# Stacked attention layers over a context, with a feed-forward block

A Trainium2 kernel in Tile, and a series of changes to it. Each change is traced through the code, then its result is given.

The kernel runs several attention layers of a token stream over a context, with a feed-forward block between them, and spills intermediate results to DRAM tiles. Operands of the projection matmuls are split into a high and a low `float32r` part, and the three pairs in `PASSES` are summed in PSUM. Attention units (`Mha`, `Gqa`) go through the stages `load`, `A`, `B`, `C`, `D` and `E` in a pipeline, while generators queued in `fill` supply projections and later-layer inputs between them. Most SBUF tiles rotate over named one-buffer slots and PSUM tiles over eight banks, with each ring's position counted in `used`. Semaphores, slot waits and the order between producers and consumers are generated from the tile accesses.

## The inputs

The reference program's inputs, by name, type and shape:

~~~text
x: float32 [8, 256, 512]
ctx_2048: float32 [8, 256, 512]
mask_BxS2_bf1: bool [8, 256]
mask_Bx1xSxS2_ff0: float32 [8, 1, 256, 256]
L0_xattn_ln1_w: float32 [512]
L0_xattn_ln1_b: float32 [512]
L0_xattn_q_w: float32 [512, 512]
L0_xattn_q_b: float32 [512]
L0_xattn_k_w: float32 [512, 512]
L0_xattn_k_b: float32 [512]
L0_xattn_v_w: float32 [512, 512]
L0_xattn_v_b: float32 [512]
L0_xattn_cproj_w: float32 [512, 512]
L0_xattn_cproj_b: float32 [512]
L0_xattn_ln2_w: float32 [512]
L0_xattn_ln2_b: float32 [512]
L0_xattn_fc_w: float32 [512, 2048]
L0_xattn_fc_b: float32 [2048]
L0_xattn_proj_w: float32 [2048, 512]
L0_xattn_proj_b: float32 [512]
L1_xattn_w_q: float32 [512, 512]
L1_xattn_w_k: float32 [512, 512]
L1_xattn_w_v: float32 [512, 512]
L1_xattn_w_o: float32 [512, 512]
L1_xattn_alpha: float32 []
L2_xattn_Wq: float32 [512, 512]
L2_xattn_bq: float32 [512]
L2_xattn_Wk: float32 [512, 128]
L2_xattn_bk: float32 [128]
L2_xattn_Wv: float32 [512, 128]
L2_xattn_bv: float32 [128]
L2_xattn_Wo: float32 [512, 512]
L2_xattn_bo: float32 [512]
L2_xattn_gamma: float32 [512]
L2_xattn_beta: float32 [512]
L3_xattn_Wq: float32 [512, 512]
L3_xattn_Wk: float32 [512, 512]
L3_xattn_Wv: float32 [512, 512]
L3_xattn_Wo: float32 [512, 512]
L3_xattn_ln_gamma: float32 [512]
L3_xattn_ln_beta: float32 [512]
L3_xattn_gate: float32 [1]
~~~

## The kernel

This version passes the check below. Parts that the changes do not touch are left out, as marked.

~~~python
from contextlib import ExitStack
import concourse.bass as bass
import concourse.tile as tile
from concourse import mybir
from concourse.masks import make_identity
from concourse._compat import with_exitstack
F = mybir.dt.float32
R = mybir.dt.float32r
U8 = mybir.dt.uint8
AF = mybir.ActivationFunctionType
ALU = mybir.AluOpType
AX = mybir.AxisListType
PSUM = bass.MemoryType.PSUM
STAGE = 4
P = 128
D = 512
PASSES = ((0, 0), (0, 1), (1, 0))
MMUS = 1.0 / 2400.0
B0, B0E = 6.2, 9.0
B2, B3 = 13, 5.0
LEAD = 4
N3, NFA = 0, 4
PRIO = 100
EL2 = 18.0
GA, GC = 0.044715, 0.7978845608028654
COLS = [
    ("qb0", 4), ("kb0", 4), ("vb0", 4), ("l1w", 4), ("l1b", 4), ("l2w", 4), ("l2b", 4),
    ("fcb", 16), ("bq2", 4), ("bk2", 1), ("lng", 4), ("lnb", 4),
]
COFF = {}
_o = 0
for _n, _c in COLS:
    COFF[_n] = (_o, _c)
    _o += _c
NCOL = _o
ROWS = ["cproj_b", "proj_b", "bo2", "g2", "b2", "bv2r"]
WORDS = dict(a=2048, b=1024, c=512)
def S(s):
    o = []
    for p in s.split(","):
        k, r = p[0], p[1:].split("-")
        o += [f"{k}{i}" for i in range(int(r[0]), int(r[-1]) + 1)]
    return o
SMALL = dict(sm1=8, st6=4, negm=3, mhl3=3, mhl=2, mx=2, mT=3)
C0_SB = dict(wk="a0-1", wv="a6-7", wq="a8-9", xs="a2-5", x8="a10-11", stg="b0-2", nat="b3-6", vo="b7-8,b11",
             h="b9-10", xt="c0-3", bc="c4-5", m="c6-9")
A0_SB = dict(stack="a12-15", wc="a0-1", w8="a2-5", x8="a10-11", at="a6-7", stg="b3,b4,b6",
             P="b5,b0-2", V="b12,b11", vo="b7", nat="b8,b9", h="b10", hc="c0-3", xt="c4-7", pa="c8-9", bc="c10")
FA_SB = dict(fw="a8-9", pw="a2-3", gs="a4-5", ys="a10-11", stg="b3,b4,b6", hl="c0-3", hr="b7-8", xt="c0-3", x32="c4-7", bc="b9")
FF_SB = dict(fw="a8-9,a12-13", pw="a2-3,a14-15", gs="a4-5,a0-1", ys="a10-11", stg="b3,b4,b12,b1", hl="b10,b5",
             hr="b6,b11,b7,b8", xt="c0-1,c5-7,c9", bc="c10")
L_SB = dict(wq="a12-13", wo="a0-1", ws="a8-9,a2", x8="a4-5,a3", es="a6", cp="a7", at="a10-11", stack="a14-15",
            ks="b0,b1", P="b2,b6,b7", nat="b3,b4", h="b5,b10,b9,b8", am="b11,b12", nd="c0-1,c4", xt="c2", p1="c3",
            bc="c5-7", V="c8,c10,c9")
L3_SB = dict(L_SB, wk="a8-9", wv="a2,a7", x8="a4-5", st5="a3", vo="b3,b4", V="b11,b12",
             xt="c2", x32="c3,c9", pa="c8,c10")
ALLP = list(range(8))
PH_PS = dict(pp=[0, 1, 2], sm=[3, 4], st=[5, 6], av=[7])
# ... lines 59 to 90 left out
):
    nc = tc.nc
    NTOK = x.shape[0]
    NB = NTOK // 256
    NG = NB // 2
    ctx.enter_context(nc.allow_non_contiguous_dma(reason="small strided loads"))
    const = ctx.enter_context(tc.tile_pool(name="const", bufs=1))
    pool = ctx.enter_context(tc.tile_pool(name="slots", bufs=1, reuse_waits="tile"))
    banks = ctx.enter_context(tc.tile_pool(name="banks", bufs=1, space=PSUM, reuse_waits="tile"))
    uid = [0]
    used = {}
    def nm(s):
        uid[0] += 1
        return f"{s}_{uid[0]}"
    class Phase:
        def __init__(self, sb, ps):
            self.sb = {k: S(v) for k, v in sb.items()}
            self.ps = ps
        def _next(self, ring):
            k = tuple(ring)
            used[k] = used.get(k, -1) + 1
            return ring[used[k] % len(ring)]
        def T(self, shape, dt, tag):
            shape = list(shape)
            if tag in SMALL:
                return pool.tile(shape, dt, tag=tag, bufs=SMALL[tag], name=nm(tag))
            s = self._next(self.sb[tag])
            words = WORDS[s[0]]
            t = pool.tile([P, words], dt, tag=s, bufs=1, name=nm(tag))
            n = 1
            for d in shape[1:]:
                n *= d
            assert n <= words, (tag, s, shape)
            t = t[: shape[0], :n]
            if len(shape) > 2:
                names = [f"d{i}" for i in range(1, len(shape))]
                t = t.rearrange(
                    f"p ({' '.join(names)}) -> p {' '.join(names)}", **{k: d for k, d in zip(names[1:], shape[2:])}
                )
            return t
        def T8(self, tag="x8"):
            t = self.T([P, 2, 2, 2, 256], R, tag)
            return [t[:, 0], t[:, 1]]
        def PS(self, tag):
            b = self._next(self.ps[tag])
            return banks.tile([P, D], F, tag=f"bank{b}", bufs=1, name=nm(tag))
    def dram(shape, name):
        return tc.dram_tile(shape, F, name=nm(name))
    def fp(ap):
        return ap.bitcast(F)
    ident = const.tile([P, P], F, name="ident")
    make_identity(nc, ident)
    ones32 = const.tile([P, 32], F, name="ones32")
    nc.gpsimd.memset(ones32, 1.0)
    mhalf = const.tile([P, 4], F, name="mhalf")
    nc.gpsimd.memset(mhalf, -0.5)
    def split(stg, w, scale=None, lo=None):
        lo = lo or nc.gpsimd
        if scale is None:
            nc.scalar.copy(w[:, 0], stg)
            lo.tensor_tensor(w[:, 1], stg, fp(w[:, 0]), ALU.subtract)
        else:
            nc.scalar.activation(w[:, 0], stg, AF.Copy, scale=scale)
            nc.vector.scalar_tensor_tensor(w[:, 1], stg, scale, fp(w[:, 0]), ALU.mult, ALU.subtract)
    def load_w(ph, src, tag, scale=None, lo=None, stag="stg"):
        ws = []
        v = src.rearrange("(i k p) n -> i p k n", k=2, p=P)
        n = src.shape[1]
        for i in range(v.shape[0]):
            stg = ph.T([P, 2, n], F, stag)
            nc.sync.dma_start(out=stg, in_=v[i])
            w = ph.T([P, 2, 2, n], R, tag)
            split(stg, w, scale, lo)
            ws.append(w)
        return ws
    def load_hl(ph, drs, tag):
        ws = []
        for d in drs:
            w = ph.T([P, 2, 2, D], R, tag)
            nc.sync.dma_start(out=fp(w), in_=d)
            ws.append(w)
        return ws
    def sel(ws, j, kc):
        return ws[kc // 2][:, j, kc % 2, :]
    def feat_mm(pt, ws, ft, xs, n=D):
        k = 0
        for kc in range(4):
# ... lines 178 to 186 left out
        return 12 * n * MMUS
    def tok_mm(pt, xs, tt, ws, n=D):
        k = 0
        for kc in range(4):
# ... lines 191 to 200 left out
    def run(gen):
        for _ in gen:
            pass
# ... lines 204 to 217 left out
    class Fillers:
        def __init__(self):
            self.q = []
            self.now = 0.0
            self.acc = 0.0
            self.step = 0
        def add(self, gen, hot=False):
            e = [gen, 0.0]
            if hot:
                self.q.insert(sum(1 for x in self.q if x[2]), e + [True])
            else:
                self.q.append(e + [False])
            return gen
        def tick(self, us, budget):
            self.now += us
            self.acc = min(self.acc + budget, 8.0)
            while self.acc > 0.0 and self.one():
                pass
        def one(self):
            for e in self.q:
                if e[1] <= self.now:
                    self.adv(e)
                    return True
            return False
# ... lines 242 to 252 left out
        def until(self, cond):
            n = 0
            while not cond():
                self.adv(self.q[0])
                n += 1
                assert n < 9000
        def drain(self):
            while self.q:
                if not self.one():
                    self.now = min(e[1] for e in self.q)
# ... lines 263 to 276 left out
    def to_feat(ph, tiles, w=None, b=None, tag="x8"):
        n = len(tiles)
        N = n * P
        m = 4 // n
        xs = ph.T8(tag) if n == 2 else [ph.T([P, 2, 2, N], R, tag) for _ in range(2)]
        for k0 in range(0, 4, m):
# ... lines 283 to 290 left out
            lo = xs[k0 // 2][:, 1, k0 % 2 : k0 % 2 + m, :]
            if w is None:
                nc.scalar.copy(hi, p3)
                nc.vector.tensor_tensor(lo, p3, fp(hi), ALU.subtract)
            else:
                x32 = ph.T([P, m, N], F, "x32" if "x32" in ph.sb else "xt")
                for k in range(m):
                    nc.vector.tensor_scalar(x32[:, k], p3[:, k], col(w, k0 + k), col(b, k0 + k), ALU.mult, ALU.add)
                nc.scalar.copy(hi, x32)
                nc.gpsimd.tensor_tensor(lo, x32, fp(hi), ALU.subtract)
        return xs
    def feat_out(ph, b, xs, wq, qd, biases):
        g, bb = divmod(b, 2)
        for f2 in range(2):
            pt = ph.PS("pp")
            for i in range(2):
                c = feat_mm(pt[:, i * 256 : (i + 1) * 256], wq, 2 * f2 + i, xs, n=256)
            nat = ph.T([P, 2, 2, 256], R, "nat")
            p3 = pt.rearrange("p (i t) -> p i t", i=2)
            if biases is None:
                nc.scalar.copy(nat[:, :, 0, :], p3)
                nc.vector.tensor_tensor(nat[:, :, 1, :], p3, fp(nat[:, :, 0, :]), ALU.subtract)
            else:
                for i in range(2):
                    hi, lo = nat[:, i, 0, :], nat[:, i, 1, :]
                    bias = biases[:, 2 * f2 + i : 2 * f2 + i + 1]
                    nc.scalar.activation(hi, p3[:, i], AF.Identity, bias=bias)
                    nc.vector.scalar_tensor_tensor(lo, p3[:, i], bias, fp(hi), ALU.add, ALU.subtract)
            if qd is q2d:
                d6 = q2d[b][f2].rearrange("i (s r) h t -> s (r h) i t", s=3)
                for s, j in enumerate((0, 1, 0)):
                    nc.sync.dma_start(out=d6[s], in_=fp(nat[:, :, j]))
            else:
                for i in range(2):
                    nc.sync.dma_start(out=qd[g][2 * f2 + i][bb].rearrange("j p t -> p j t"), in_=fp(nat[:, i]))
            yield 2 * c
    class Pair(list):
        def free(self):
            free_h.append(self.slot)
    def load_pair(ph, src, tag="h"):
        if ph.sb[tag][0][0] == "b":
            t = ph.T([P, 2, D], F, tag)
            nc.sync.dma_start(out=t, in_=src)
            return [t[:, 0], t[:, 1]]
        ts = []
        for i in range(2):
            t = ph.T([P, D], F, tag)
            nc.sync.dma_start(out=t, in_=src[:, i])
            ts.append(t)
        return ts
    class Lazy:
        def __init__(self, ph):
            self.ph, self.t = ph, None
        def __getitem__(self, i):
            if self.t is None:
                self.t = self.ph.T8("at")
            return self.t[i]
    free_h = []
    def take_pair(ph, src):
        s = free_h.pop(0)
        t = pool.tile([P, WORDS[s[0]]], F, tag=s, bufs=1, name=nm("h"))[:, : 2 * D].rearrange("p (i d) -> p i d", i=2)
        nc.sync.dma_start(out=t, in_=src)
        r = Pair([t[:, 0], t[:, 1]])
        r.slot = s
        return r
    def nat_d(name):
        return [[dram([2, 2, P, 256], name) for _ in range(4)] for _ in range(NG)]
    xp = x.rearrange("(b i p) d -> b p i d", i=2, p=P)
    cp_ = ctxn.rearrange("(b i p) d -> b p i d", i=2, p=P)
    outp = out.rearrange("(b i p) d -> b p i d", i=2, p=P)
    hd = [dram([P, 2, D], "hd") for _ in range(NB)]
    h1d = [dram([P, 2, D], "h1d") for _ in range(NB)]
    h2d = [dram([P, 2, D], "h2d") for _ in range(NB)]
    k0d, q0d, k3d, q3d = (nat_d(n) for n in ("k0d", "q0d", "k3d", "q3d"))
    v0d = [dram([P, 2, D], "v0d") for _ in range(NB)]
    v3d = [dram([P, 2, D], "v3d") for _ in range(NB)]
    q2d = [[dram([2, 96, 4, 256], "q2d") for _ in range(2)] for _ in range(NB)]
    k2d = [dram([96, 4, 2, 256], "k2d") for _ in range(4)]
    avd = [[dram([P, D], "avd") for _ in range(4)] for _ in range(NB)]
    med = [dram([P, 2, 2, D], "med") for _ in range(2)]
    wkvd = dram([P, 2, 2, D], "wkvd")
    mnd = [dram([P, 2, 2, D], "mnd") for _ in range(2)]
    ph1 = Phase(C0_SB, dict(pp=ALLP))
    def load_ctx(ph, g):
        xs = []
        v = ctxT[:, g * D : (g + 1) * D].rearrange("(i k p) n -> i p k n", k=2, p=P)
        for i in range(2):
            stg = ph.T([P, 2, D], F, "stg")
            nc.sync.dma_start(out=stg, in_=v[i])
            t = ph.T([P, 2, 2, D], R, "xs")
            split(stg, t, None, nc.vector)
            xs.append(t)
        return xs
    wk = load_w(ph1, wk0, "wk")
    xs0 = load_ctx(ph1, 0)
    colst = const.tile([P, NCOL], F, name="colst")
    nc.sync.dma_start(out=colst, in_=cols_in)
    scal = const.tile([P, 2], F, name="scal")
# ... lines 389 to 395 left out
    anyv = const.tile([NB, 1], F, name="anyv")
    nc.vector.tensor_reduce(anyv, mrow, AX.X, ALU.max)
    anyv_d = dram([NB, 1], "anyv_d")
    nc.sync.dma_start(out=anyv_d, in_=anyv)
    anyb = const.tile([P, NB], F, name="anyb")
# ... lines 401 to 405 left out
    def cols(name):
        o, n = COFF[name]
        return colst[:, o : o + n]
    def col(name, i):
        return cols(name)[:, i : i + 1]
    def bcrow(ph, name):
        t = ph.T([P, D], F, "bc")
        i = ROWS.index(name)
        nc.sync.dma_start(out=t, in_=rows_in[i : i + 1, :].to_broadcast([P, D]))
        return t
    SC32 = 1.0 / 32.0**0.5
    qbs = const.tile([P, 4], F, name="qbs")
    nc.vector.tensor_scalar(qbs, cols("qb0"), SC32, None, ALU.mult)
    def values(ph, xs, tts, wv, vd):
        for kt in range(2):
            pt = ph.PS("pp")
            c = tok_mm(pt, xs, tts + kt, wv)
            V = ph.T([P, D], F, "vo")
            nc.scalar.copy(V, pt)
            nc.sync.dma_start(out=vd[:, kt], in_=V)
            yield c
    TR = 8 * 2 * P * MMUS
    class Features:
        def __init__(self, ph, src, w, bias, tag):
            self.__dict__.update(ph=ph, w=w, bias=bias)
            self.hs = load_pair(ph, src, tag)
        def make(self):
            layer_norm_tiles(self.ph, self.hs, 1e-5)
            return to_feat(self.ph, self.hs, self.w, self.bias)
    def kv0(g, xs):
# ... lines 436 to 439 left out
        for ft in range(4):
# ... lines 441 to 443 left out
            nc.vector.scalar_tensor_tensor(k32, pt, col("kb0", ft), mbc, ALU.add, ALU.mult)
            nat = ph1.T([P, 2, 2, 256], R, "nat")
            k3 = k32.rearrange("p (b t) -> p b t", b=2)
            nc.scalar.copy(nat[:, :, 0, :], k3)
            nc.gpsimd.tensor_tensor(nat[:, :, 1, :], k3, fp(nat[:, :, 0, :]), ALU.subtract)
            nc.sync.dma_start(
                out=k0d[g][ft].rearrange("b j p t -> p (b j) t"), in_=fp(nat.rearrange("p b j t -> p (b j) t"))
            )
            yield c
        for bb in range(2):
            yield from values(ph1, xs, 2 * bb, wv, v0d[2 * g + bb])
    wv = load_w(ph1, wv0, "wv")
    run(kv0(0, xs0))
    wq = load_w(ph1, wq0, "wq", scale=SC32)
    fs = [Features(ph1, xp[b], "l1w", "l1b", "h") for b in range(2)]
    xs1 = load_ctx(ph1, 1)
    for b in range(2):
        run(feat_out(ph1, b, fs[b].make(), wq, q0d, qbs))
    run(kv0(1, xs1))
    run(kv0(2, load_ctx(ph1, 2)))
    xs3 = load_ctx(ph1, 3)
    class Ring:
        def __init__(self, ts):
            self.ts = ts
            self.i = -1
        def next(self):
            self.i += 1
            return self.ts[self.i % len(self.ts)]
    def flat(t):
        return fp(t).rearrange("p h t -> p (h t)")
    class Mha:
        NCH = 4
        US = 0.6
        ELAG = 2.0
        def __init__(self, ph, st, b, ft, qd, kd, vbias):
            self.__dict__.update(ph=ph, st=st, b=b, ft=ft, vbias=vbias)
            g, bb = divmod(b, 2)
            self.qv = qd[g][ft][bb].rearrange("j (d h) t -> (j d) (h t)", h=4)
            self.kv = kd[g][ft][bb].rearrange("j (d h) t -> (j d) (h t)", h=4)
        def load(self):
            b = self.b
            self.qs, self.ks = self.st.next(), self.st.next()
            qf, kf = flat(self.qs), flat(self.ks)
            nc.sync.dma_start(out=kf[0:32], in_=self.kv[0:32])
            nc.sync.dma_start(out=kf[32:96], in_=self.kv)
            nc.sync.dma_start(out=qf[0:64], in_=self.qv)
            nc.sync.dma_start(out=qf[64:96], in_=self.qv[0:32])
            nc.sync.dma_start(
                out=fp(self.ks)[96:97], in_=mb0_d[b : b + 1, :].unsqueeze(1).to_broadcast([1, 4, 256])
            )
        def A(self, h):
            ph, qs, ks = self.ph, self.qs, self.ks
            if h == 0:
                self.negm = ph.T([P, 8], F, "negm")
            pt = ph.PS("sm")
            for qt in range(2):
                nc.tensor.matmul(
                    pt[:, qt * 256 : (qt + 1) * 256],
                    lhsT=qs[0:97, h, qt * P : (qt + 1) * P],
                    rhs=ks[0:97, h, :],
                    start=True,
                    stop=True,
                )
            nc.vector.tensor_reduce(
                self.negm[:, 2 * h : 2 * h + 2], pt.rearrange("p (q k) -> p q k", q=2), AX.X, ALU.max, negate=True
            )
            if h == 3:
                m = self.mhl = ph.T([P, 2, 8], R, "mhl3")
                nc.gpsimd.tensor_copy(m[:, 0], self.negm)
                nc.gpsimd.tensor_tensor(m[:, 1], self.negm, fp(m[:, 0]), ALU.subtract)
        def B(self):
            ph = self.ph
            mp = ph.PS("pp")
            nc.tensor.transpose(mp[0:16, 0:P], fp(self.mhl.rearrange("p j c -> p (j c)")), ident)
            mT = ph.T([32, P], R, "mT")[0:16]
            nc.scalar.copy(mT, mp[0:16, 0:P])
            nc.sync.dma_start(out=flat(self.qs)[97:99], in_=fp(mT))
        def C(self, h):
            ph, qs, ks = self.ph, self.qs, self.ks
            if h == 0:
                self.av = ph.PS("av")
            if h % 2 == 0:
                self.prev = self.p if h else None
                self.p = ph.T([P, 2, 2, 256], F, "P")
            pt = ph.PS("st")
            for kt in range(2):
                nc.tensor.matmul(
                    pt[:, kt * 256 : (kt + 1) * 256],
                    lhsT=ks[0:99, h, kt * P : (kt + 1) * P],
                    rhs=qs[0:99, h, :],
                    start=True,
                    stop=True,
                )
            nc.scalar.activation(self.p[:, h % 2].rearrange("p k t -> p (k t)"), pt, AF.Exp)
            if h == 2:
                self.AV(0, self.prev)
        def AV(self, hp, p):
            ph, av = self.ph, self.av
            pa = ph.T([P, 2, 256], F, "pa")
            nc.gpsimd.tensor_tensor(pa, p[:, :, 0, :], p[:, :, 1, :], ALU.add)
            for kt in range(2):
                for hh in range(2):
                    h = 2 * hp + hh
                    nc.tensor.matmul(
                        av[32 * h : 32 * h + 32, 0:256],
                        lhsT=self.V[:, kt, (self.ft * 4 + h) * 32 : (self.ft * 4 + h + 1) * 32],
                        rhs=p[:, hh, kt, :],
                        start=(kt == 0),
                        stop=False,
                        skip_group_check=True,
                    )
            for hh in range(2):
                h = 2 * hp + hh
                nc.tensor.matmul(
                    av[32 * h : 32 * h + 32, 256:512],
                    lhsT=ones32,
                    rhs=pa[:, hh, :],
                    start=False,
                    stop=True,
                    skip_group_check=True,
                )
        def D(self):
            self.AV(1, self.p)
            ph, av, ft = self.ph, self.av, self.ft
            rc = ph.T([P, 2, 256], F, "xt")
            r, o = rc[:, 0], rc[:, 1]
            if self.ph is ph2 and tanh_table[0]:
                nc.vector.reciprocal(r, av[:, 256:512])
            else:
                nc.scalar.activation(r, av[:, 256:512], AF.Ln)
                nc.scalar.activation(r, r, AF.Exp, scale=-1.0)
            nc.vector.tensor_tensor(o, av[:, 0:256], r, ALU.mult)
            hi, lo = self.at[ft // 2][:, 0, ft % 2, :], self.at[ft // 2][:, 1, ft % 2, :]
            if self.vbias is None:
                nc.scalar.copy(hi, o)
                nc.gpsimd.tensor_tensor(lo, o, fp(hi), ALU.subtract)
            else:
                bias = col(self.vbias, ft)
                nc.scalar.activation(hi, o, AF.Identity, bias=bias)
                nc.vector.scalar_tensor_tensor(lo, o, bias, fp(hi), ALU.add, ALU.subtract)
        def E(self):
            pass
# ... lines 586 to 622 left out
    tg = const.tile([P, 1], F, name="tg")
    nc.scalar.activation(tg, scal[:, 1:2], AF.Tanh)
    tc.keep_in_program_order(nc.scalar.preload_act_table_set("natural_log_exp_and_others"))
    def stacks(ph, tag, n):
        o = []
        for _ in range(n):
            t = ph.T([P, 2, 4, 256], R, tag)
            o += [t[:, 0], t[:, 1]]
        return o
    st0 = stacks(ph2, "stack", 4)
    for t in st0:
        nc.gpsimd.memset(fp(t[96:P]), 1.0)
    def proj(ph, b, at, wo, tiles, out_tile):
        for tt in range(2):
            pt = ph.PS("pp")
            c = tok_mm(pt, at, tt, wo)
            out_tile(b, tt, pt, tiles[tt])
            yield c
    def a0_in(b):
        ts = load_pair(ph2, xp[b])
        for t in ts:
            nc.gpsimd.tensor_tensor(t, t, cb, ALU.add)
        return ts
    def a0_out(b, tt, pt, t):
        nc.vector.tensor_tensor(t, pt, t, ALU.add)
        nc.sync.dma_start(out=hd[b][:, tt], in_=t)
        done0[0] += tt
    def fold(ph, wa, wb, dr):
        for jc in range(4):
            pt = ph.PS("pp")
# ... lines 653 to 661 left out
    def l0_x(b):
        return Features(ph2, xp[b], "l1w", "l1b", "hc")
    def l3_x(b):
        return Features(ph2, cp_[b], "lng", "lnb", "hc")
# ... lines 666 to 709 left out
    def a0_before(t):
# ... lines 711 to 716 left out
        if t % 4 == 0:
            fill.until(lambda: done0[0] >= b - 1)
            V = ph2.T([P, 2, D], F, "V")
# ... lines 720 to 723 left out
    def a0_after(t):
        if t % 4 == 1:
            res[t // 4] = a0_in(t // 4)
        if t % 4 == 3:
            fill.add(proj(ph2, t // 4, units0[t].at, wcs["w"], res[t // 4], a0_out), hot=True)
    ph3 = Phase(FF_SB, dict(pp=ALLP))
    class FeedForward:
        def __init__(self):
            self.ph = Phase(FA_SB, PH_PS)
            self.n = 0
            self.fc = 0
            self.w = {}
        def load_h(self, g, tag):
            return load_pair(self.ph, hd[2 * g], tag) + load_pair(self.ph, hd[2 * g + 1], tag)
        def feats(self, hs):
            return to_feat(self.ph, layer_norm_tiles(self.ph, hs, 1e-5), "l2w", "l2b", tag="ys")
        def load(self, n):
            if n < 4 * NG:
                j = n % 4
                self.w[n] = (
                    load_w(self.ph, wfc[:, j * D : (j + 1) * D], "fw", lo=nc.gpsimd),
                    load_w(self.ph, wpr[j * D : (j + 1) * D, :], "pw", lo=nc.vector),
                )
        def start(self):
            self.pb = bcrow(self.ph, "proj_b")
            self.load(0)
            self.ys = self.feats(self.load_h(0, "hl"))
            yield 4 * TR
        def steps(self, m):
            for _ in range(m):
# ... lines 754 to 785 left out
                if more:
                    if self.ph is not ph3:
                        nxt = self.load_h(g + 1, "hl")
                    layer_norm_tiles(self.ph, nxt, 1e-5)
                for tt in range(4):
# ... lines 791 to 793 left out
                    if j == 3:
                        b, i = 2 * g + tt // 2, tt % 2
                        nc.sync.dma_start(out=h1d[b][:, i] if STAGE > 1 else outp[b][:, i], in_=hs[tt])
                    if more and tt == 1:
                        self.ys = to_feat(self.ph, nxt, "l2w", "l2b", tag="ys")
# ... lines 799 to 803 left out
    fill.add(a0_fill())
    pipeline(units0, a0_before, a0_after, lambda t: B0 if 2 <= t < len(units0) else B0E)
    fill.drain()
    ff.ph = ph3
    run(ff.steps((4 * NG if STAGE == 1 else 4 * NG - 1) - ff.n))
    if STAGE == 1:
        return
    ph3.ps = PH_PS
    free_h += S(L_SB["h"])
    ph5, ph6 = Phase(L_SB, PH_PS), Phase(L3_SB, PH_PS)
    bq25 = const.tile([P, 4], F, name="bq25")
    nc.gpsimd.tensor_scalar(bq25, cols("bq2"), 0.25, None, ALU.mult)
    w2od = dram([D, D], "w2od")
    for x_ in range(2):
        nc.sync.dma_start(
            out=w2od.rearrange("(c r x) n -> x c r n", r=16, x=2)[x_],
            in_=w2o.rearrange("(c x r) n -> x c r n", x=2, r=16)[x_],
        )
    zero = ph5.T([96, 2048], F, "ws")
    nc.gpsimd.memset(zero, 0.0)
    for t in k2d:
        nc.sync.dma_start(out=t.rearrange("r f u t -> r (f u t)"), in_=zero)
    class Context:
        def __init__(self, b):
            self.b = b
        def load(self):
            b = self.b
            self.we = load_hl(ph5, med, "ws")
            self.xs = ph5.T8()
            stg = ph5.T([P, 2, 2, 256], F, "nat")
            nc.sync.dma_start(
                out=stg.rearrange("p i k n -> p (i k) n"),
                in_=ctxT[:, b * 256 : (b + 1) * 256].rearrange("(i p) n -> p i n", p=P),
            )
            for i in range(2):
                split(stg[:, i], self.xs[i])
            (w,) = load_hl(ph5, [wkvd], "ws")
            w = w.rearrange("p i s (j k n) -> p (i s) j k n", j=2, k=2)
            self.wk = [w[:, 0], w[:, 1]]
            self.wv = [w[:, 2], w[:, 3]]
        def scores_side(self):
            es = ph5.T([P, 2, 2, 2, 256], R, "es")
            self.es = [es[:, 0], es[:, 1]]
            for i in range(2):
# ... lines 848 to 851 left out
                nc.scalar.copy(self.es[i][:, 0], p3)
                nc.vector.tensor_tensor(self.es[i][:, 1], p3, fp(self.es[i][:, 0]), ALU.subtract)
                yield 2 * c
            self.wn = load_hl(ph5, mnd, "ws")
        def kv(self):
            b, xs = self.b, self.xs
            pt = ph5.PS("pp")
            c = feat_mm(pt, self.wk, 0, xs, n=256)
            nat = ph5.T([P, 2, 2, 256], R, "nat")
            hi, lo = nat[:, 0, 0, :], nat[:, 0, 1, :]
            nc.scalar.activation(hi, pt[:, 0:256], AF.Identity, bias=col("bk2", 0))
            nc.vector.scalar_tensor_tensor(lo, pt[:, 0:256], col("bk2", 0), fp(hi), ALU.add, ALU.subtract)
            for s, j in enumerate((0, 0, 1)):
                for u in range(2):
                    r = 32 * s + 16 * u
                    nc.sync.dma_start(
                        out=k2d[b % 4][r : r + 16, :, u, :].rearrange("d f t -> (d f) t"),
                        in_=fp(nat[64 * u : 64 * u + 64, 0, j]),
                    )
            yield c
            pt = ph5.PS("pp")
            for kt in range(2):
                c = tok_mm(pt[:, kt * P : (kt + 1) * P], xs, kt, self.wv, n=P)
            self.vo = ph5.T([P, 2, 8, 32], F, "V")
            nc.gpsimd.memset(self.vo[:, :, :, 16:32], 1.0)
            for kt in range(2):
                nc.vector.tensor_tensor(
                    self.vo[:, kt, :, 0:16],
                    pt[:, kt * P : (kt + 1) * P].rearrange("p (v d) -> p v d", d=16),
                    bvr.rearrange("p (v d) -> p v d", d=16),
                    ALU.add,
                )
            yield 2 * c
        def rows(self, kt):
# ... lines 886 to 891 left out
            yield c
    class L1:
        def __init__(self, b):
            self.b = b
        def load(self):
            self.hs = hts[self.b] = take_pair(ph5, h1d[self.b])
        def features(self):
            self.xs = to_feat(ph5, self.hs)
# ... lines 900 to 932 left out
        def transpose(self):
            tp = ph5.PS("pp")
            for kt in range(2):
                for qt in range(2):
# ... lines 937 to 940 left out
                    )
            self.pT = ph5.T([P, 2, 2, 256], R, "nat")
            t3 = tp.rearrange("p (k t) -> p k t", k=2)
            nc.scalar.copy(self.pT[:, 0], t3)
            nc.vector.tensor_tensor(self.pT[:, 1], t3, fp(self.pT[:, 0]), ALU.subtract)
        def output(self, cp):
            hs = self.hs
            for qt in range(2):
                pt = ph5.PS("pp")
                k = 0
                for kt in range(2):
                    for pj, cj in PASSES:
                        nc.tensor.matmul(
                            pt,
                            lhsT=self.pT[:, pj, kt, qt * P : (qt + 1) * P],
# ... lines 956 to 960 left out
                nc.vector.scalar_tensor_tensor(hs[qt], pt, self.cf[:, qt : qt + 1], hs[qt], ALU.mult, ALU.add)
                yield 6 * D * MMUS
    last = {}
    POOL_ADDS = ((0, 1), (1, 1), (2, 1))
    class Gqa:
        NCH = 4
        US = 0.8
        ELAG = EL2
        def __init__(self, st, kst, b, ft):
            self.__dict__.update(ph=ph5, st=st, kst=kst, b=b, ft=ft)
        def load(self):
            self.qs, self.ks = self.st.next(), self.kst.next()
            b, (f2, i) = self.b, divmod(self.ft, 2)
            nc.sync.dma_start(out=flat(self.qs)[0:96], in_=q2d[b][f2][i].rearrange("r h t -> r (h t)"))
            nc.sync.dma_start(out=fp(self.ks)[0:96], in_=k2d[b % 4][:, self.ft])
        def A(self, h):
            ph = self.ph
            if h == 0:
                self.mx = ph.T([P, 2, 4, 2], F, "mx")
            pts = [ph.PS("sm") for _ in range(2)]
            for qt in range(2):
                nc.tensor.matmul(
                    pts[qt],
                    lhsT=self.qs[0:96, h, qt * P : (qt + 1) * P],
                    rhs=self.ks[0:96].rearrange("p u k -> p (u k)"),
                    start=True,
                    stop=True,
                )
            for qt in range(2):
                for u in range(2):
                    t = pts[qt][:, u * 256 : (u + 1) * 256]
                    nc.vector.tensor_tensor_reduce(
                        out=t,
                        in0=t,
                        in1=self.am[:, qt, :],
                        scale=1.0,
                        scalar=-3.0e38,
                        op0=ALU.add,
                        op1=ALU.max,
                        accum_out=self.mx[:, u, h, qt : qt + 1],
                    )
            if h == 3:
                self.mhl = ph.T([P, 2, 2, 8], R, "mhl")
                m3 = self.mx.rearrange("p u h q -> p u (h q)")
                nc.vector.tensor_scalar(self.mhl[:, :, 0, :], m3, -1.0, None, ALU.mult)
                nc.vector.scalar_tensor_tensor(
                    self.mhl[:, :, 1, :], m3, -1.0, fp(self.mhl[:, :, 0, :]), ALU.mult, ALU.subtract
                )
        def B(self):
            ph = self.ph
            mp = ph.PS("pp")
            nc.tensor.transpose(mp[0:32, 0:P], fp(self.mhl.rearrange("p u j c -> p (u j c)")), ident)
            mT = ph.T([32, P], R, "mT")
            nc.scalar.copy(mT, mp[0:32, 0:P])
            nc.sync.dma_start(out=flat(self.qs)[96:100], in_=fp(mT))
        def C(self, i):
            ph = self.ph
            hp, u = divmod(i, 2)
            if i == 0:
                self.av = ph.PS("av")
                self.ps = []
            p = ph.T([P, 2, 2, 256], F, "P")
            for kt in range(2):
                pt = ph.PS("st")
                nc.tensor.matmul(
                    pt,
                    lhsT=self.ks[0:100, u, kt * P : (kt + 1) * P],
                    rhs=self.qs[0:100, 2 * hp : 2 * hp + 2, :].rearrange("p h t -> p (h t)"),
                    start=True,
                    stop=True,
                )
                am = self.amT[:, kt, :].unsqueeze(1).to_broadcast([P, 2, 256])
                p3 = pt.rearrange("p (h t) -> p h t", h=2)
                if (i, kt) in POOL_ADDS:
                    nc.scalar.copy(p[:, kt], p3)
                    last["pool"] = nc.gpsimd.tensor_tensor(p[:, kt], p[:, kt], am, ALU.add).ins
                else:
                    nc.vector.tensor_tensor(p[:, kt], p3, am, ALU.add)
            pf = p.rearrange("p k h t -> p (k h t)")
            last["act"] = nc.scalar.activation(pf, pf, AF.Exp).ins
            self.ps.append(p)
            if i == 2:
                self.AV(0)
        def AV(self, hp):
            for kt in range(2):
                for u in range(2):
                    g = 2 * u + hp
                    nc.tensor.matmul(
                        self.av[32 * g : 32 * g + 32, :],
                        lhsT=self.vo[:, kt, 2 * self.ft + u, :],
                        rhs=self.ps[2 * hp + u][:, kt].rearrange("p h t -> p (h t)"),
                        start=(kt == 0),
                        stop=(kt == 1),
                        skip_group_check=True,
                    )
        def D(self):
            self.AV(1)
            ph = self.ph
            b, ft = self.b, self.ft
            avs = ph.T([P, D], F, "xt")
            nc.scalar.copy(avs, self.av)
            nc.sync.dma_start(out=avd[b][ft], in_=avs)
            self.nd = ph.T([P, 2, 256], F, "nd")
            dv = avd[b][ft].rearrange("(g n r) (x t) -> n g r x t", g=4, n=2, x=2)
            for n in range(2):
                nc.sync.dma_start(out=self.nd[:, n, :], in_=dv[n])
        def E(self):
            with tc.issue_after(last["act"]), tc.issue_after(last["pool"]):
                self.E_()
        def E_(self):
            nd, ft = self.nd, self.ft
            nc.scalar.activation(nd[:, 1, :], nd[:, 1, :], AF.Ln)
            nc.scalar.activation(nd[:, 1, :], nd[:, 1, :], AF.Exp, scale=-1.0)
            nc.gpsimd.tensor_tensor(nd[:, 0, :], nd[:, 0, :], nd[:, 1, :], ALU.mult)
            hi, lo = self.at[ft // 2][:, 0, ft % 2, :], self.at[ft // 2][:, 1, ft % 2, :]
            nc.gpsimd.tensor_copy(hi, nd[:, 0, :])
            nc.gpsimd.tensor_tensor(lo, nd[:, 0, :], fp(hi), ALU.subtract)
    hts, vos, rows = {}, {}, {}
    wts = {}
    posted = set()
    ready, k3n = [0], [N3]
    def l12_fill():
# ... lines 1083 to 1091 left out
        for b in range(NB):
            while fill.step < 4 * b - LEAD:
                yield -1.0
            d = Context(b + 1) if b + 1 < NB else None
            vos[b] = c.vo
            yield from a.scores(c.es)
            if d:
# ... lines 1099 to 1127 left out
    def l3_fill():
        free_h.append("a6")
        w = dict(
            q=load_w(ph6, w3qT, "wq", scale=SC32, stag="nat"),
            k=load_w(ph6, w3kT, "wk", stag="nat"),
            v=load_w(ph6, w3vT, "wv", stag="nat"),
        )
        nq, nk = 0, N3
        def multiply(job):
            kind, b, xs = job
            if kind == "q":
                yield from feat_out(ph6, b, xs, w["q"], q3d, None)
                ready[0] += 1
            else:
                yield from feat_out(ph6, b, xs, w["k"], k3d, None)
                yield from values(ph6, xs, 0, w["v"], v3d[b])
                k3n[0] += 1
        made = loaded = None
        while True:
            job = None
            if nq < NB and nq in posted and (nq <= nk or nk == NB):
                job = ("q", nq, take_pair(ph6, h2d[nq]))
                nq += 1
            elif nk < NB and nk <= nq + 3:
                job = ("k", nk, take_pair(ph6, cp_[nk]))
                nk += 1
            if not (job or made or loaded):
                if nq == nk == NB:
                    return
                yield -1.0
                continue
            nxt = None
            if loaded:
                kind, b, hs = loaded
                if kind == "k":
                    layer_norm_tiles(ph6, hs, 1e-5)
                nxt = (kind, b, to_feat(ph6, hs, *(("lng", "lnb") if kind == "k" else ())))
                hs.free()
                yield 2 * TR
            if made:
                yield from multiply(made)
            made, loaded = nxt, job
# ... lines 1170 to 1185 left out
    gco = const.tile([P, NB], F, name="gco")
# ... lines 1187 to 1189 left out
    def a3_out(b, tt, pt, t):
        nc.vector.scalar_tensor_tensor(t, pt, gco[:, b : b + 1], t, ALU.mult, ALU.add)
        nc.sync.dma_start(out=outp[b][:, tt], in_=t)
        if tt:
            res[b].free()
    n2 = 4 * NB
    bvr = const.tile([P, P], F, name="bvr")
# ... lines 1197 to 1200 left out
    st = stacks(ph5, "stack", 2)
    kst = [ph5.T([P, 4, 256], R, "ks") for _ in range(2)]
    one = const.tile([4, 256], F, name="one")
    nc.gpsimd.memset(one, 1.0)
    for t in kst:
        nc.gpsimd.memset(fp(t), 0.0)
        for i in range(4):
            u = i % 2
            nc.sync.dma_start(out=fp(t)[96 + 2 * u : 98 + 2 * u, i, :], in_=one[0:2])
    for t in st:
        nc.gpsimd.memset(fp(t[96:P]), 0.0)
    ring2 = Ring(st)
    ringk = Ring([t[:, 2 * i : 2 * i + 2] for t in kst for i in range(2)])
    ring3 = Ring([])
    units = [Gqa(ring2, ringk, b, ft) for b in range(NB) for ft in range(4)]
    units += [Mha(ph6, ring3, b, ft, q3d, k3d, None) for b in range(NB) for ft in range(4)]
    def before2(t):
        if t % 4:
            return
        b = t // 4
        fill.until(lambda: ready[0] > b)
        if b == NB - 1:
            fill.add(l3_fill())
        if b == 0:
            wts["o2"] = load_w(ph5, w2od, "wo", stag="nat")
        m = ph5.T([P, 2, 2, 256], F, "am")
        am, amT = m[:, 0], m[:, 1]
        nc.sync.dma_start(out=am, in_=amask[b].rearrange("(q p) k -> p q k", p=P))
        nc.sync.dma_start(out=amT, in_=amaskT[b].rearrange("(q p) k -> p q k", p=P))
        at = Lazy(ph5)
        for ft in range(4):
            units[t + ft].__dict__.update(am=am, amT=amT, vo=vos[b], at=at)
    def before3(t):
        b, ft = divmod(t - n2, 4)
        if b == 0:
            if ft == 0:
                ring3.ts = stacks(ph6, "st5", 1) + [st[0], st[1], kst[0], st[2], st[3], kst[1]]
            for t_ in ring3.ts[2 * ft : 2 * ft + 2]:
                nc.gpsimd.memset(fp(t_[96:P]), 1.0)
        if ft == 0:
            fill.until(lambda: ready[0] > NB + b and k3n[0] > b)
            V = ph6.T([P, 2, D], F, "V")
# ... lines 1243 to 1246 left out
    def after(t):
        b = (t % n2) // 4
        if t >= n2 and t % 4 == 1:
            res[b] = take_pair(ph6, h2d[b])
        if t % 4 == 3:
            if t < n2:
                fill.add(l2_post(b, units[t].at), hot=True)
            else:
                fill.until(lambda: "o3" in wts)
                fill.add(proj(ph5, b, units[t].at, wts["o3"], res[b], a3_out), hot=True)
    pipeline(
        units,
# ... lines 1259 to 1263 left out
_OUTS = [((8, 256, 512), "float32")]
# ... lines 1265 to 1267 left out
    def c(a):
        return np.ascontiguousarray(a)
    def headw(w):
        return c(w.reshape(512, 4, 4, 32).transpose(0, 1, 3, 2).reshape(512, 512))
    def vcol(v, n):
        return v.reshape(n, 128).T
    def headv(v):
        return v.reshape(4, 4, 32).transpose(0, 2, 1).reshape(4, 128).T
# ... lines 1276 to 1329 left out
def kernel(**inputs):
# ... lines 1331 to 1338 left out
    for name, a in _layout(inputs).items():
        arrays[f"in_{name}_dram"] = a
        args.append(
            nc.dram_tensor(f"in_{name}_dram", a.shape, _mybir.dt.from_np(a.dtype), kind="ExternalInput").ap()
        )
    ntok = shape[0] * shape[1]
    args.append(nc.dram_tensor("out_0_dram", (ntok, shape[2]), _mybir.dt.float32, kind="ExternalOutput").ap())
# ... lines 1346 to 1350 left out
~~~

## The check

Each version is built for the chip and then run in the instruction-level simulator with its race detector on. The run must end, and the outputs must be finite and agree with the reference within bounds. A version can fail by a data race (a PSUM bank conflict among them), a semaphore race, a deadlock, NaN or inf, wrong values, a read of memory that it has not written, or a refusal by the build. The simulator fills memory that was never written with NaN and refuses most reads of bytes that still belong to an earlier tile. Tile gives a tile its slot at its first write; tiles of one tag take their slots in the order in which the code first writes them, while other ready work may be reordered; a deadlock over slots is found when the kernel is built.

## Change 1, to the kernel above

~~~diff
--- before.py
+++ after.py
@@ -316,14 +316,16 @@
                     bias = biases[:, 2 * f2 + i : 2 * f2 + i + 1]
                     nc.scalar.activation(hi, p3[:, i], AF.Identity, bias=bias)
                     nc.vector.scalar_tensor_tensor(lo, p3[:, i], bias, fp(hi), ALU.add, ALU.subtract)
-            if qd is q2d:
-                d6 = q2d[b][f2].rearrange("i (s r) h t -> s (r h) i t", s=3)
-                for s, j in enumerate((0, 1, 0)):
-                    nc.sync.dma_start(out=d6[s], in_=fp(nat[:, :, j]))
-            else:
-                for i in range(2):
+            for i in range(2):
+                if qd is q2d:
+                    stack_out(q2d[b][2 * f2 + i], nat[:, i], (0, 2, 1))
+                else:
                     nc.sync.dma_start(out=qd[g][2 * f2 + i][bb].rearrange("j p t -> p j t"), in_=fp(nat[:, i]))
             yield 2 * c
+    def stack_out(dr, nat, places):
+        d5 = dr.rearrange("(u s d) f t -> s u (d f) t", u=2, s=3)
+        for s, j in zip(places, (0, 0, 1)):
+            nc.sync.dma_start(out=d5[s], in_=fp(nat[:, j]))
     class Pair(list):
         def free(self):
             free_h.append(self.slot)
@@ -364,8 +366,8 @@
     k0d, q0d, k3d, q3d = (nat_d(n) for n in ("k0d", "q0d", "k3d", "q3d"))
     v0d = [dram([P, 2, D], "v0d") for _ in range(NB)]
     v3d = [dram([P, 2, D], "v3d") for _ in range(NB)]
-    q2d = [[dram([2, 96, 4, 256], "q2d") for _ in range(2)] for _ in range(NB)]
-    k2d = [dram([96, 4, 2, 256], "k2d") for _ in range(4)]
+    q2d = [[dram([96, 4, 256], "q2d") for _ in range(4)] for _ in range(NB)]
+    k2d = [dram([96, 4, 256], "k2d") for _ in range(NB)]
     avd = [[dram([P, D], "avd") for _ in range(4)] for _ in range(NB)]
     med = [dram([P, 2, 2, D], "med") for _ in range(2)]
     wkvd = dram([P, 2, 2, D], "wkvd")
@@ -813,16 +815,6 @@
     ph5, ph6 = Phase(L_SB, PH_PS), Phase(L3_SB, PH_PS)
     bq25 = const.tile([P, 4], F, name="bq25")
     nc.gpsimd.tensor_scalar(bq25, cols("bq2"), 0.25, None, ALU.mult)
-    w2od = dram([D, D], "w2od")
-    for x_ in range(2):
-        nc.sync.dma_start(
-            out=w2od.rearrange("(c r x) n -> x c r n", r=16, x=2)[x_],
-            in_=w2o.rearrange("(c x r) n -> x c r n", x=2, r=16)[x_],
-        )
-    zero = ph5.T([96, 2048], F, "ws")
-    nc.gpsimd.memset(zero, 0.0)
-    for t in k2d:
-        nc.sync.dma_start(out=t.rearrange("r f u t -> r (f u t)"), in_=zero)
     class Context:
         def __init__(self, b):
             self.b = b
@@ -861,13 +853,7 @@
             hi, lo = nat[:, 0, 0, :], nat[:, 0, 1, :]
             nc.scalar.activation(hi, pt[:, 0:256], AF.Identity, bias=col("bk2", 0))
             nc.vector.scalar_tensor_tensor(lo, pt[:, 0:256], col("bk2", 0), fp(hi), ALU.add, ALU.subtract)
-            for s, j in enumerate((0, 0, 1)):
-                for u in range(2):
-                    r = 32 * s + 16 * u
-                    nc.sync.dma_start(
-                        out=k2d[b % 4][r : r + 16, :, u, :].rearrange("d f t -> (d f) t"),
-                        in_=fp(nat[64 * u : 64 * u + 64, 0, j]),
-                    )
+            stack_out(k2d[b], nat[:, 0], (0, 1, 2))
             yield c
             pt = ph5.PS("pp")
             for kt in range(2):
@@ -970,9 +956,10 @@
             self.__dict__.update(ph=ph5, st=st, kst=kst, b=b, ft=ft)
         def load(self):
             self.qs, self.ks = self.st.next(), self.kst.next()
-            b, (f2, i) = self.b, divmod(self.ft, 2)
-            nc.sync.dma_start(out=flat(self.qs)[0:96], in_=q2d[b][f2][i].rearrange("r h t -> r (h t)"))
-            nc.sync.dma_start(out=fp(self.ks)[0:96], in_=k2d[b % 4][:, self.ft])
+            nc.sync.dma_start(out=flat(self.qs)[0:96], in_=q2d[self.b][self.ft].rearrange("r h t -> r (h t)"))
+            for u in range(2):
+                r = slice(48 * u, 48 * u + 48)
+                nc.sync.dma_start(out=fp(self.ks)[r, u, :], in_=k2d[self.b][r, self.ft, :])
         def A(self, h):
             ph = self.ph
             if h == 0:
@@ -1061,9 +1048,10 @@
             nc.scalar.copy(avs, self.av)
             nc.sync.dma_start(out=avd[b][ft], in_=avs)
             self.nd = ph.T([P, 2, 256], F, "nd")
-            dv = avd[b][ft].rearrange("(g n r) (x t) -> n g r x t", g=4, n=2, x=2)
+            dv = avd[b][ft].rearrange("(g n r) (x t) -> n g x r t", g=4, n=2, x=2)
             for n in range(2):
-                nc.sync.dma_start(out=self.nd[:, n, :], in_=dv[n])
+                for g in range(4):
+                    nc.sync.dma_start(out=self.nd[32 * g : 32 * g + 32, n, :], in_=dv[n, g])
         def E(self):
             with tc.issue_after(last["act"]), tc.issue_after(last["pool"]):
                 self.E_()
@@ -1222,7 +1210,7 @@
         if b == NB - 1:
             fill.add(l3_fill())
         if b == 0:
-            wts["o2"] = load_w(ph5, w2od, "wo", stag="nat")
+            wts["o2"] = load_w(ph5, w2o, "wo", stag="nat")
         m = ph5.T([P, 2, 2, 256], F, "am")
         am, amT = m[:, 0], m[:, 1]
         nc.sync.dma_start(out=am, in_=amask[b].rearrange("(q p) k -> p q k", p=P))
~~~

The change stores `q2d` and `k2d` rows per `u` through `stack_out`, loads two 48-row blocks into `ks`, gathers `nd` per `g`, and drops `w2od` and the zero fill. Two things are to be checked: whether the rows and columns of `ks` that `load` skips hold zeros whenever `A` and `C` read them, and whether the row order of `nd` matches that of `w2o`.

`nc.gpsimd.memset(fp(t), 0.0)` clears each whole `[P, 4, 256]` tile of `kst`, and `one` is then copied into rows 96 to 99. Every `Gqa.load` into a half of such a tile writes the same two blocks: rows 0 to 47 at `u` 0 and rows 48 to 95 at `u` 1. The other two blocks keep the memset's zeros, so `A` over `ks[0:96]` and `C` over `ks[0:100, u]` see zeros there. Row 48u+16s+d of the queries holds high, low, high from `(0, 2, 1)`, and of the keys high, high, low from `(0, 1, 2)`: the three wanted products.

`avd` row 32g+16n+r, column 256x+t now lands through `dv[n, g]` on partition 32g+16x+r, and four blocks of 32 fill 128 partitions. The dropped copy read `w2o` rows as `(c x r)`, that is 32c+16x+r. `load_w` gives chunk `ft`, partition p, row 128ft+p, so c = 4ft+g and the orders are equal. Both `n` halves share the order, so numerators meet their own denominators.

Verdict: it passes the check.

Result: the version passed the check.

## Change 2, on top of change 1

~~~diff
--- before.py
+++ after.py
@@ -1048,10 +1048,9 @@
             nc.scalar.copy(avs, self.av)
             nc.sync.dma_start(out=avd[b][ft], in_=avs)
             self.nd = ph.T([P, 2, 256], F, "nd")
-            dv = avd[b][ft].rearrange("(g n r) (x t) -> n g x r t", g=4, n=2, x=2)
+            dv = avd[b][ft].rearrange("(g n r) (x t) -> n g r x t", g=4, n=2, x=2)
             for n in range(2):
-                for g in range(4):
-                    nc.sync.dma_start(out=self.nd[32 * g : 32 * g + 32, n, :], in_=dv[n, g])
+                nc.sync.dma_start(out=self.nd[:, n, :], in_=dv[n])
         def E(self):
             with tc.issue_after(last["act"]), tc.issue_after(last["pool"]):
                 self.E_()
~~~

The change replaces the four per-`g` loads of each half of `nd` by one load per `n`, through a view of `avd` with `r` before `x`. Two things are to be checked: whether the partition order of `nd`, carried into `at`, matches the row order of the weights in `wts["o2"]`, and whether each load of `dv[n]` fills all 128 partitions of `nd[:, n, :]`.

`avd[b][ft]` holds at row 32g+16n+r, column 256x+t, element r of half `n`. The new view lists `r` before `x`, so `dv[n]` puts that element on partition 32g+2r+x. `E_` multiplies the two halves partition by partition and writes `at` on the same partitions. `load_w` reads `w2o` through `"(i k p) n -> i p k n"`, so partition p of chunk `ft` is contracted with row 128ft+p.

The rows of `w2o` run as c, x, r: the kernel's copy into `w2od` read them as `"(c x r) n -> x c r n"`, and the version it starts from gathers `nd` on 32g+16x+r. The equation 2r+x = 16x+r holds only for r=0, x=0 and for r=15, x=1. Partition 1 carries r=0, x=1 but meets the weight row of r=1, x=0. So 30 of every 32 rows, 480 of 512, are mispaired.

`dv[n]` has 4·16·2 = 128 rows of 256, which fill `nd[:, n, :]`, and both halves are permuted alike. Everything read is written and finite, but the projection sums wrong pairs and the output is wrong.

Verdict: it gives wrong values.

Result: the version gave wrong values.

~~~text
output 0 (8, 256, 512): relative error 2.990e-01 (under 2e-2 is asked for); farthest at (6, 208, 498): 2.023932933807373 for -0.21621286869049072
~~~

## Change 3, to the kernel above

~~~diff
--- before.py
+++ after.py
@@ -21,6 +21,7 @@
 LEAD = 4
 N3, NFA = 0, 4
 PRIO = 100
+BURST = 4000
 EL2 = 18.0
 GA, GC = 0.044715, 0.7978845608028654
 COLS = [
@@ -471,6 +472,22 @@
             return self.ts[self.i % len(self.ts)]
     def flat(t):
         return fp(t).rearrange("p h t -> p (h t)")
+    class Burst:
+        def __enter__(self):
+            self.prev = None
+            return self
+        def __call__(self, o, lhsT, rhs, start, stop):
+            def mm():
+                self.prev = nc.tensor.matmul(
+                    o, lhsT=lhsT, rhs=rhs, start=start, stop=stop, skip_group_check=True
+                ).ins
+            if self.prev is None:
+                mm()
+            else:
+                with tc.issue_after(self.prev), tc.high_priority(BURST):
+                    mm()
+        def __exit__(self, *a):
+            return False
     class Mha:
         NCH = 4
         US = 0.6
@@ -1042,17 +1059,17 @@
             if i == 2:
                 self.AV(0)
         def AV(self, hp):
-            for kt in range(2):
-                for u in range(2):
-                    g = 2 * u + hp
-                    nc.tensor.matmul(
-                        self.av[32 * g : 32 * g + 32, :],
-                        lhsT=self.vo[:, kt, 2 * self.ft + u, :],
-                        rhs=self.ps[2 * hp + u][:, kt].rearrange("p h t -> p (h t)"),
-                        start=(kt == 0),
-                        stop=(kt == 1),
-                        skip_group_check=True,
-                    )
+            with Burst() as mm:
+                for kt in range(2):
+                    for u in (1, 0):
+                        g = 2 * u + hp
+                        mm(
+                            self.av[32 * g : 32 * g + 32, :],
+                            self.vo[:, kt, 2 * self.ft + u, :],
+                            self.ps[2 * hp + u][:, kt].rearrange("p h t -> p (h t)"),
+                            kt == 0,
+                            kt == 1,
+                        )
         def D(self):
             self.AV(1)
             ph = self.ph
~~~

The change adds a `Burst` helper that chains matmuls with `tc.issue_after` at raised priority, and issues the matmuls of `Gqa.AV` through it with `u` reversed. Two things are to be checked: whether the order edges and `BURST` priority leave a schedule in which every slot is freed, and whether each quadrant of `self.av` still gets its `start` matmul before its accumulating one.

`AV` traces four matmuls: `kt` 0 for `u` 1 and `u` 0, then `kt` 1 for the same two. The first runs plainly. The other three carry an edge to `self.prev`, traced just before on the same engine, so every edge points backwards. Their `ps` operands come from `C` calls traced earlier: `AV(0)` at `i == 2` reads entries 0 and 1, which fit together in the three-slot ring `P="b2,b6,b7"`. In `AV(0)` the plain matmul is the first write of `av` and claims bank 7; the raised ones write a tile that has its slot already. The priority therefore takes no slot out of turn, and each `P` slot is freed by the same readers.

With `g = 2 * u + hp`, `AV(0)` writes quadrants 2 and 0 and `AV(1)` quadrants 3 and 1. The chain puts each quadrant's `kt == 0` matmul two places before its `kt == 1` one. The Trainium skill (TensorE: Matmul & The Clock Gate) states that matmuls start and complete in program order, so each accumulation finds the bits its own start set.

Verdict: it passes the check.

Result: the version passed the check.

## Change 4, to the kernel above

~~~diff
--- before.py
+++ after.py
@@ -1222,7 +1222,7 @@
         if b == NB - 1:
             fill.add(l3_fill())
         if b == 0:
-            wts["o2"] = load_w(ph5, w2od, "wo", stag="nat")
+            wts["o2"] = load_w(ph5, w2o, "wo", stag="nat")
         m = ph5.T([P, 2, 2, 256], F, "am")
         am, amT = m[:, 0], m[:, 1]
         nc.sync.dma_start(out=am, in_=amask[b].rearrange("(q p) k -> p q k", p=P))
~~~

The change loads `wts["o2"]` from `w2o` instead of `w2od`, leaving the copies that fill `w2od` and the view `dv` of `avd` as they were. Two things are to be checked: whether the row order of `w2o` matches the partition order in which `nd` fills `at`, and whether `w2od`, written but no longer read here, leaves the build and slot order sound.

`dv` is `"(g n r) (x t) -> n g r x t"`, so `nd` holds the element r of head x in group g on partition 32g+2r+x, and `E_` writes `at` in that order. `load_w` pairs partition p of chunk `ft` with source row 128ft+p. The two copies into `w2od` move `w2o` row 32c+16x+r, from `"(c x r) n -> x c r n"`, to row 32c+2r+x, from `"(c r x) n -> x c r n"`, which is the order of `nd` with c = 4ft+g. Read from `w2o` directly, the weights keep the order 32c+16x+r.

The two orders meet only where 2r+x = 16x+r, at r=0, x=0 and at r=15, x=1. Partition 2 carries r=1, x=0 and is multiplied by the row of r=2, x=0. In each group of 32 rows 30 are mispaired, 480 of 512 in all, so the contraction adds wrong products and the error reaches the output.

The copies into `w2od` still run and need no reader. `load_w` makes the same two `"nat"` and two `"wo"` tiles from a 512 by 512 source, so slots and their order are unchanged.

Verdict: it gives wrong values.

Result: the version gave wrong values.

~~~text
output 0 (8, 256, 512): relative error 2.990e-01 (under 2e-2 is asked for); farthest at (6, 208, 498): 2.023932695388794 for -0.21621286869049072
~~~
